# A change to a kernel

A Trainium2 kernel in Tile. Each change is traced through the code before it is run; then its result is given, and at the end why.

## The inputs

From the reference program:

~~~python
kernel_name = 'mk_gnn_preln_d1_gnn_r8_884bc8'
~~~

The reference program's inputs, by name, type and shape:

~~~text
x: float32 [12500, 128]
src: int32 [400000]
dst: int32 [400000]
edge_attr_32: float32 [400000, 32]
edge_weight1: float32 [400000, 1]
node_vec1: float32 [12500, 1]
L0_gnn_w_src: float32 [128, 128]
L0_gnn_b_src: float32 [128]
L0_gnn_w_dst: float32 [128, 128]
L0_gnn_fc_w1: float32 [32, 64]
L0_gnn_fc_b1: float32 [64]
L0_gnn_fc_w2: float32 [64, 64]
L0_gnn_fc_b2: float32 [64]
L0_gnn_fc_w3: float32 [64, 128]
L0_gnn_fc_b3: float32 [128]
L0_gnn_w_sep: float32 [128, 256]
L0_gnn_b_sep: float32 [256]
L0_gnn_alpha_dot: float32 [1, 8, 16]
L0_gnn_w_proj: float32 [128, 128]
L0_gnn_b_proj: float32 [128]
~~~

## The kernel

This version passes the check below. Parts that the changes do not touch are left out, as marked.

~~~python
from contextlib import ExitStack
import numpy as np
import concourse.bass as bass
import concourse.tile as tile
from concourse import mybir
from concourse.bass import ds
from concourse.masks import make_identity
from concourse._compat import with_exitstack
F32 = mybir.dt.float32
BF16 = mybir.dt.bfloat16
I32 = mybir.dt.int32
AF = mybir.ActivationFunctionType
ALU = mybir.AluOpType
AX = mybir.AxisListType
PSUM = bass.MemoryType.PSUM
DRAM = bass.MemoryType.DRAM
P = 128
C = 128
H = 8
RAD = 32
BANK = 512
FC = 64
ROW = C + H
RESTART = -(2.0**126)
SKIP = 2.0**20
LN_EPS = 1e-5
RP = 125
TPI = 125
SORT_T = 25
CH = 4
GRP = 16
T = 125
TS = 4
SEC = T * TS
W = 64
PR = 2 * SEC
MP = 8
MQ = 2 * MP
LAG = 12
@with_exitstack
def gnn_kernel(ctx: ExitStack, tc: tile.TileContext, a: dict, out: bass.AP):
    nc = tc.nc
    x, src, dst = a["x"], a["src"], a["dst"]
    ea, ew = a["edge_attr_32"], a["edge_weight1"]
    N, E = x.shape[0], src.shape[0]
    NB = -(-N // P)
    NT = E // P
    RC = E // RP
    NS = E // SEC
    NP = E // PR
    NM = NP // MP
    assert NT * P == E and RC * RP == E and NT % TPI == 0 and NT % SORT_T == 0
    assert NB <= P and N < SKIP and NP * PR == E and NM * MP == NP
    dram = ctx.enter_context(tc.tile_pool(name="dram", bufs=1, space=DRAM))
    const = ctx.enter_context(tc.tile_pool(name="const", bufs=1))
    t_src = dram.tile([N, C], F32, name="t_src")
    t_dst = dram.tile([N + W, C], F32, name="t_dst")
    agg = dram.tile([N + W, ROW], F32, name="agg")
    xb = dram.tile([N, C], F32, name="xb")
    win = dram.tile([NS * W, ROW], F32, name="win")
    ends_d = dram.tile([1, 2 * NS + 2], I32, name="ends_d")
    max_d = dram.tile([H, 2 * NS], F32, name="max_d")
    sc_d = [dram.tile([MP // 2, P, SEC], F32, name=f"sc_d{i}") for i in range(2)]
    dstp = dram.tile([E + 2, 1], I32, name="dstp")
    same = dram.tile([1, E + 1], BF16, name="same")
    src_s = dram.tile([E, 1], I32, name="src_s")
    ew_s = dram.tile([E, 1], F32, name="ew_s")
    ea_s = dram.tile([E, RAD], F32, name="ea_s")
    NF = N // P
    tail = N - NF * P
    assert NB == NF + 1
    XG = 14
# ... lines 73 to 76 left out
    Q = len(quads)
    def rows(t):
        return P if t < NF else tail
    def blocks(t0, t1):
        return [(P, t0, min(t1, NF))] * (t0 < NF) + [(tail, NF, NB)] * (t1 > NF)
    ident = const.tile([P, P], F32, name="ident")
    make_identity(nc, ident)
    eps = const.tile([P, 1], F32, name="eps")
    nc.vector.memset(eps, LN_EPS)
    ones = const.tile([P, P], F32, name="ones")
    nc.vector.memset(ones, 1.0)
    carry = const.tile([P, 3, 1], F32, name="carry")
    nc.vector.memset(carry, 0.0)
    bad = const.tile([1, 1], I32, name="bad")
    lane = const.tile([P, P], F32, name="lane")
    nc.gpsimd.iota(lane, pattern=[[1, P]], base=0, channel_multiplier=0,
                   allow_small_or_imprecise_dtypes=True)
    part = const.tile([P, 1], F32, name="part")
# ... lines 95 to 98 left out
    z = const.tile([RP, zc * ROW], F32, name="z")
    nc.gpsimd.memset(z, 0.0)
    base = const.tile([1, 2, NP], I32, name="base")
    dst_h = dst.rearrange("(k f e) -> f k e", f=2, e=SEC)
    def zero(i):
        av = agg[0:N, :].rearrange("(p t) c -> p (t c)", p=RP)
        nc.sync.dma_start(out=av[:, i * zc * ROW:(i + 1) * zc * ROW], in_=z)
        if i == 0:
            nc.sync.dma_start(out=agg[N:N + W, :], in_=z[:W, 0:ROW])
    NZ = N // RP // zc
    def mark():
        with tc.tile_pool(name="mark", bufs=1) as mp:
            cur = mp.tile([RP, RC], I32, name="cur")
            prev = mp.tile([RP, RC], I32, name="prev")
            nc.sync.dma_start(out=cur, in_=dstp[1:E + 1, :].rearrange("(p c) o -> p (c o)", p=RP))
            nc.sync.dma_start(out=prev, in_=dstp[0:E, :].rearrange("(p c) o -> p (c o)", p=RP))
            sm = mp.tile([RP, RC], BF16, name="sm")
            nc.vector.tensor_tensor(sm, prev, cur, op=ALU.not_equal)
            nc.vector.tensor_scalar(sm, sm, RESTART, None, op0=ALU.mult)
            nc.sync.dma_start(out=same[:, 0:E].rearrange("o (p c) -> (o p) c", p=RP), in_=sm)
    with tc.tile_pool(name="node", bufs=2) as np_, tc.tile_pool(name="node1", bufs=1) as n1, \
            tc.tile_pool(name="node_ps", bufs=2, space=PSUM) as nps, tc.manual_schedule():
        x_all = n1.tile([P, NB, C], F32, name="x_all")
        w_nodes = n1.tile([P, 2, C], F32, name="w_nodes")
        nc.scalar.dma_start(out=w_nodes[:, 0, :], in_=a["w_src"])
        nc.scalar.dma_start(out=w_nodes[:, 1, :], in_=a["w_dst"])
        for t0, t1 in groups:
            nc.sync.dma_start(out=x_all[:, t0:t1, :], in_=x_v[:, t0:t1, :])
        nc.sync.dma_start(out=x_all[:tail, NF, :], in_=x[NF * P:, :])
        w1b = const.tile([P, P], F32, name="w1b")
        nc.vector.memset(w1b, 0.0)
        w2b = const.tile([P, P], F32, name="w2b")
        w3b = const.tile([P, C], F32, name="w3b")
        b12 = const.tile([P, 2], F32, name="b12")
        CC = E // P
        cur = n1.tile([P, CC + 1], I32, name="cur")
        nc.vector.memset(cur[0:1, 0:1], -1)
        ends = n1.tile([100, 8, 2], I32, name="ends")
        eb = n1.tile([P, NS, 2], I32, name="eb")
        wt = {name: const.tile(shape, F32, name="c_" + name) for name, shape in (
# ... lines 139 to 142 left out
        def load_targets():
            nc.sync.dma_start(out=cur[:, 1:CC + 1], in_=dst.rearrange("(p c) -> p c", p=P))
            at = dst[CC - 1:CC]
            with nc.allow_non_contiguous_dma(reason="single targets"):
                nc.sync.dma_start(out=cur[1:P, 0:1], in_=bass.AP(at.tensor, at.offset, [[CC, P - 1], [1, 1]]))
                for f in range(2):
                    nc.sync.dma_start(out=base[:, f, :], in_=dst_h[f:f + 1, :, 0])
                at = dst[0:1]
                nc.sync.dma_start(out=ends, in_=bass.AP(
                    at.tensor, at.offset, [[8 * SEC, 100], [SEC, 8], [SEC - 1, 2]]))
# ... lines 153 to 170 left out
        mv = n1.tile([P, NB, 2], F32, name="mv")
        nc.vector.memset(mv, 1.0)
        rstd = n1.tile([P, NB], F32, name="rstd")
        shift = n1.tile([P, NB], F32, name="shift")
        hs, hTs = {}, {}
        G = 8
        def stats(t0, t1):
            for t in range(t0, t1):
                n = rows(t)
                st = np_.tile([P, nc.vector.BN_STATS_DIM], F32, name="st", bufs=4)
                nc.vector.bn_stats(st[:n], x_all[:n, t, :])
                nc.vector.bn_aggr(mv[:n, t, :], st[:n])
            s = slice(t0, t1)
            nc.scalar.activation(rstd[:, s], mv[:, s, 1], AF.Sqrt, bias=eps, scale=1.0)
            nc.vector.reciprocal(rstd[:, s], rstd[:, s])
            nc.vector.scalar_tensor_tensor(shift[:, s], mv[:, s, 0], -1.0, rstd[:, s],
                                           op0=ALU.mult, op1=ALU.mult)
        def norm(i):
            t0, t1 = quads[i]
            hs[i] = np_.tile([P, 4, C], F32, name="h", bufs=3)
            for t in range(t0, t1):
                n = rows(t)
                nc.scalar.activation(hs[i][:n, t - t0, :], x_all[:n, t, :], AF.Relu,
                                     bias=shift[:n, t:t + 1], scale=rstd[:n, t:t + 1])
        def turn(i):
            t0, t1 = quads[i]
            h = hs.pop(i)
            pt = nps.tile([P, 4, P], F32, name="pt")
            for t in range(t0, t1):
                n = rows(t)
                nc.tensor.transpose(pt[:, t - t0, :n], h[:n, t - t0, :], ident[:n, :n])
            hTs[i] = np_.tile([P, 4, P], F32, name="hT", bufs=3)
            w = (t1 - t0 - 1) * P + rows(t1 - 1)
            nc.vector.tensor_copy(hTs[i].rearrange("p u n -> p (u n)")[:, :w],
                                  pt.rearrange("p u n -> p (u n)")[:, :w])
        def products(i):
            t0, t1 = quads[i]
            hT = hTs.pop(i)
            ms = np_.tile([P, 2, 4, C], F32, name="ms", bufs=6)
            for v0 in range(t0, t1, 2):
                vs = range(v0, min(v0 + 2, t1))
                pm = nps.tile([P, 2, 2, C], F32, name="pm", bufs=4)
# ... lines 213 to 228 left out
        def fits():
            gt = n1.tile([P, CC], BF16, name="gt")
            nc.vector.tensor_tensor(gt, cur[:, 0:CC], cur[:, 1:CC + 1], op=ALU.is_gt)
            cnt = n1.tile([P, 2], F32, name="cnt")
            nc.vector.memset(cnt, 0.0)
            nc.vector.tensor_reduce(cnt[:, 0:1], gt, AX.X, ALU.add)
            span = n1.tile([100, 8], F32, name="span")
# ... lines 236 to 238 left out
            tot = nps.tile([1, 1], F32, name="tot", bufs=1)
# ... lines 240 to 244 left out
            none = n1.tile([1, 2], I32, name="none")
# ... lines 246 to 251 left out
        w_score = const.tile([C, C], F32, name="w_score")
        w_s = const.tile([C, 32], F32, name="w_s")
        b_s = const.tile([P, 1], F32, name="b_s")
        tgt = const.tile([P, NP], F32, name="tgt")
        far = const.tile([P, NS], BF16, name="far")
        v_out = const.tile([P, C], F32, name="v_out")
        def cuts():
            sm = n1.tile([P, CC], BF16, name="sm")
# ... lines 260 to 266 left out
            bvb = n1.tile([C, P], F32, name="bvb")
            nc.vector.tensor_copy(bvb, b_v.to_broadcast([C, P]))
            pv = nps.tile([P, 4, P], F32, name="pt")
            nc.tensor.matmul(pv[:, 0, :], bvb, w_proj, start=True, stop=True)
            nc.vector.tensor_copy(v_out, pv[:, 0, :])
            pb = nps.tile([P, 1], F32, name="pb", bufs=1)
# ... lines 273 to 302 left out
    def edges(src_r, ew_r, ea_t, key):
# ... lines 304 to 306 left out
        with tc.tile_pool(name=f"idx_{key}", bufs=1) as ip, \
                tc.tile_pool(name=f"ld_{key}", bufs=3) as lp, \
                tc.tile_pool(name=f"gt_{key}", bufs=6) as gp, \
                tc.tile_pool(name=f"sb_{key}", bufs=2) as sp, \
                tc.tile_pool(name=f"ps_{key}", bufs=2, space=PSUM) as pp, \
                tc.For_i(0, NT // TPI, 1, name=f"edges_{key}") as it:
            rows = ip.tile([TPI, 4, P], F32, name="rows")
            ri = ip.tile([TPI, 3, P], I32, name="ri")
# ... lines 315 to 319 left out
            go_on = ip.tile([TPI, P], F32, name="go_on")
# ... lines 321 to 323 left out
            cps = pp.tile([P, 4, P], F32, name="mlp")
            for k in range(4):
                nc.tensor.transpose(cps[:, k, :TPI], rows[:, k, :], ident[:TPI, :TPI])
            idx = ip.tile([P, 3, TPI], I32, name="idx")
            nc.vector.tensor_copy(idx, cps[:, 0:3, :TPI])
            wcol = ip.tile([P, TPI], F32, name="wcol")
            nc.vector.tensor_copy(wcol, cps[:, 3, :TPI])
            loaded = {}
            def loads(g):
                t0, n = g * GRP, min(GRP, TPI - g * GRP)
                e_t = lp.tile([P, GRP, RAD], F32, name="e_t")
                nc.sync.dma_start(out=e_t[:, :n, :], in_=ea_t[:, ds(it * TPI + t0, n), :])
                s_t = lp.tile([P, GRP * P], BF16, name="s_t")
                nc.scalar.dma_start(
                    out=s_t[:, :n * P],
                    in_=same[0:1, ds(it * (TPI * P) + t0 * P, n * P)].to_broadcast([P, n * P]))
                loaded[g] = (e_t, s_t)
            gathered = {}
            def gather(c):
                t0, n = chunks[c]
                gs = gp.tile([P, CH, C], F32, name="gs")
                gd = gp.tile([P, CH, C], F32, name="gd")
                for j in range(n):
                    for k, (g, table) in enumerate(((gs, t_src), (gd, t_dst))):
                        nc.gpsimd.indirect_dma_start(
                            out=g[:, j, :], out_offset=None, in_=table[:, :],
                            in_offset=bass.IndirectOffsetOnAxis(ap=idx[:, k, t0 + j:t0 + j + 1], axis=0))
                gathered[c] = (gs, gd)
            fronts = {}
            def front(c):
# ... lines 354 to 358 left out
                pe = pp.tile([RAD, CH * P], F32, name="mlp")
                for j in range(n):
                    nc.tensor.transpose(pe[:, j * P:(j + 1) * P], e_t[:, o + j, :], ident)
                eT = sp.tile([RAD, CH * P], F32, name="eT")
                nc.scalar.copy(eT[:, :w], pe[:, :w])
                p1 = pp.tile([FC, CH * P], F32, name="mlp")
                nc.tensor.matmul(p1[:, :w], w1, eT[:, :w], start=True, stop=True)
                h1 = sp.tile([FC, CH * P], F32, name="h1")
                nc.scalar.activation(h1[:, :w], p1[:, :w], AF.Silu, bias=b1, scale=1.0)
                dg = sp.tile([P, CH, P], F32, name="dg")
# ... lines 369 to 371 left out
                pm = pp.tile([P, CH * P], F32, name="msg")
# ... lines 373 to 377 left out
                p2 = pp.tile([FC, CH * P], F32, name="mlp")
                nc.tensor.matmul(p2[:, :w], w2, h1[:, :w], start=True, stop=True)
                h2 = sp.tile([FC, CH * P], F32, name="h2")
                nc.scalar.activation(h2[:, :w], p2[:, :w], AF.Silu, bias=b2, scale=1.0)
                p3 = pp.tile([C, CH * P], F32, name="mlp")
                nc.tensor.matmul(p3[:, :w], w3, h2[:, :w], start=True, stop=True)
                rad = sp.tile([C, CH * P], F32, name="rad")
                nc.scalar.activation(rad[:, :w], p3[:, :w], AF.Identity, bias=b3, scale=1.0)
                mT = sp.tile([C, CH * P], F32, name="mT", bufs=4)
                nc.vector.tensor_mul(mT[:, :w], pm[:, :w], rad[:, :w])
                pa = pp.tile([C, CH * P], F32, name="msg")
                nc.tensor.matmul(pa[:, :w], w_a, mT[:, :w], start=True, stop=True)
                al = sp.tile([C, CH * P], F32, name="al", bufs=4)
                nc.scalar.activation(al[:, :w], pa[:, :w], AF.Identity, bias=b_a, scale=1.0)
                sl = sp.tile([C, CH * P], F32, name="sl")
# ... lines 393 to 397 left out
            def scores(c):
# ... lines 399 to 403 left out
                S = pp.tile([C, CH * P], F32, name="sv")
                nc.tensor.matmul(S[:, :w], w_score, al[:, :w], start=True, stop=True)
                X = sp.tile([C, 3, CH * P + 1], F32, name="X", bufs=5)
# ... lines 407 to 413 left out
                ex = sp.tile([C, 2, CH * P], F32, name="ex", bufs=4)
# ... lines 415 to 421 left out
            def sums(c):
# ... lines 423 to 425 left out
                V = pp.tile([C, CH * P], F32, name="sv")
                nc.tensor.matmul(V[:, :w], w_v, mT[:, :w], start=True, stop=True)
                wv = sp.tile([C, CH * P], F32, name="wv")
# ... lines 429 to 440 left out
            def send(c):
                t0, n = chunks[c]
                X = states[c][0]
                ob = sp.tile([P, CH, ROW], F32, name="ob", bufs=3)
                for j0 in range(0, n, 2):
                    m = min(2, n - j0)
                    po = pp.tile([P, 2, ROW], F32, name="po")
# ... lines 448 to 460 left out
            NC = len(chunks)
# ... lines 462 to 485 left out
    def sort():
# ... lines 487 to 490 left out
        T = SORT_T
        with tc.tile_pool(name="so1", bufs=1) as k1, tc.tile_pool(name="so2", bufs=2) as k2, \
                tc.tile_pool(name="so_ps", bufs=1, space=PSUM) as kp:
            lane = k1.tile([P, P], F32, name="lane")
            nc.gpsimd.iota(lane, pattern=[[1, P]], base=0, channel_multiplier=0,
                           allow_small_or_imprecise_dtypes=True)
            part = k1.tile([P, 1], F32, name="part")
            nc.gpsimd.iota(part, pattern=[[0, 1]], base=0, channel_multiplier=1,
                           allow_small_or_imprecise_dtypes=True)
            below = k1.tile([P, P], F32, name="below")
            nc.vector.tensor_scalar(below, lane, part, None, op0=ALU.is_lt)
            above = k1.tile([P, P], F32, name="above")
            nc.vector.tensor_scalar(above, lane, part, None, op0=ALU.is_gt)
            place = k1.tile([P, NB], F32, name="place")
            nc.vector.memset(place, 0.0)
            def columns(it, more):
                ri = k2.tile([T, 2, P], I32, name="ri")
                nc.sync.dma_start(out=ri[:, 0, :], in_=dst_r[ds(it * T, T), :])
                lh = k2.tile([T, 2, P], I32, name="lh")
                nc.vector.tensor_scalar(lh[:, 0, :], ri[:, 0, :], P - 1, None, op0=ALU.bitwise_and)
                nc.vector.tensor_scalar(lh[:, 1, :], ri[:, 0, :], 7, None, op0=ALU.logical_shift_right)
                rows = k2.tile([T, 5, P], F32, name="rows")
                nc.vector.tensor_copy(rows[:, 0:2, :], lh)
                k = 2
                if more:
                    nc.sync.dma_start(out=ri[:, 1, :], in_=src_r[ds(it * T, T), :])
                    nc.sync.dma_start(out=rows[:, 4, :], in_=ew_r[ds(it * T, T), :])
                    nc.vector.tensor_copy(rows[:, 2:4, :], ri)
                    k = 5
                cp = kp.tile([P, 5, 32], F32, name="cp")
                for q in range(k):
                    nc.tensor.transpose(cp[:, q, :T], rows[:, q, :], ident[:T, :T])
                cols = k2.tile([P, 5, T], F32, name="cols")
                nc.vector.tensor_copy(cols[:, :k, :], cp[:, :k, :T])
                return cols
            def digits(cols, t):
                lo = k2.tile([P, P], F32, name="lo")
                nc.vector.tensor_scalar(lo, lane, cols[:, 0, t:t + 1], None, op0=ALU.is_equal)
                hi = k2.tile([P, NB], F32, name="hi")
                nc.vector.tensor_scalar(hi, lane[:, :NB], cols[:, 1, t:t + 1], None, op0=ALU.is_equal)
                return lo, hi
            with tc.For_i(0, NT // T, 1, name="count") as it:
                cols = columns(it, False)
                pc = kp.tile([P, NB], F32, name="pc")
                for t in range(T):
# ... lines 536 to 538 left out
            tot = kp.tile([P, NB], F32, name="pc")
            nc.tensor.matmul(tot, ones, place, start=True, stop=True)
            inc = k1.tile([P, NB], F32, name="inc")
            zer = k1.tile([P, NB], F32, name="zer")
            nc.vector.memset(zer, 0.0)
            nc.vector.tensor_tensor_scan(inc, tot, zer, 0.0, op0=ALU.add, op1=ALU.add)
            exc = k1.tile([P, NB], F32, name="exc")
            nc.vector.tensor_sub(exc, inc, tot)
            low = kp.tile([P, NB], F32, name="pg")
            nc.tensor.matmul(low, above, place, start=True, stop=True)
            nc.vector.tensor_add(place, low, exc)
            with tc.For_i(0, NT // T, 1, name="place") as it:
                cols = columns(it, True)
                ids = k2.tile([P, 2, T], I32, name="ids")
                nc.vector.tensor_copy(ids, cols[:, 2:4, :])
                e_t = k2.tile([P, T, RAD], F32, name="e_t")
                nc.sync.dma_start(out=e_t, in_=ea_t[:, ds(it * T, T), :])
                for t in range(T):
                    lo, hi = digits(cols, t)
                    lp = kp.tile([P, P], F32, name="lp")
                    nc.tensor.transpose(lp, lo, ident)
                    loT = k2.tile([P, P], F32, name="loT")
                    nc.vector.tensor_copy(loT, lp)
                    pg = kp.tile([P, NB], F32, name="pg")
                    nc.tensor.matmul(pg, loT, place, start=True, stop=True)
                    at = k2.tile([P, NB], F32, name="at")
                    nc.vector.tensor_mul(at, pg, hi)
                    base = k2.tile([P, 1], F32, name="base")
                    nc.vector.tensor_reduce(base, at, AX.X, ALU.add)
                    rp = kp.tile([P, P], F32, name="rp")
                    nc.tensor.transpose(rp, cols[:, 2, t:t + 1].to_broadcast([P, P]), ident)
                    eq = k2.tile([P, P], F32, name="eq")
                    nc.vector.scalar_tensor_tensor(eq, rp, cols[:, 2, t:t + 1], below,
                                                   op0=ALU.is_equal, op1=ALU.mult)
                    rank = k2.tile([P, 1], F32, name="rank")
                    nc.vector.tensor_reduce(rank, eq, AX.X, ALU.add)
                    pos = k2.tile([P, 2], I32, name="pos")
                    nc.vector.tensor_add(pos[:, 0:1], base, rank)
                    nc.vector.tensor_scalar(pos[:, 1:2], pos[:, 0:1], 1.0, None, op0=ALU.add)
                    pc = kp.tile([P, NB], F32, name="pc")
                    nc.tensor.matmul(pc, lo, hi, start=True, stop=True)
                    nc.vector.tensor_add(place, pc, place)
                    for table, row, q in ((ea_s, e_t[:, t, :], 0), (ew_s, cols[:, 4, t:t + 1], 0),
                                          (src_s, ids[:, 1, t:t + 1], 0), (dstp, ids[:, 0, t:t + 1], 1)):
                        nc.gpsimd.indirect_dma_start(
                            out=table[:, :], in_=row, in_offset=None,
                            out_offset=bass.IndirectOffsetOnAxis(ap=pos[:, q:q + 1], axis=0))
    def windows():
        src_t = src.rearrange("(t p) -> t p", p=T)
        dst_t = dst.rearrange("(t p) -> t p", p=T)
        ea_t = ea.rearrange("(k f p t) c -> k p f (t c)", f=2, p=T, t=TS)
        dst_p = dst.rearrange("(k f e) -> f k e", f=2, e=SEC)
        ew_p = ew.rearrange("(k e) o -> o k e", e=PR)
        with tc.tile_pool(name="wk2", bufs=2) as sp, tc.tile_pool(name="ps", bufs=1, space=PSUM) as pp, \
                tc.manual_schedule(), ExitStack() as held:
            lp = held.enter_context(tc.tile_pool(name="ld", bufs=2))
            prep, e_g, d_g, w_g, md, gath = {}, {}, {}, {}, {}, {}
            eTs, h1s, h2s, ohT, m3, mr, mTs, als, S_all, sms, Ps, Pem, pvx, ohs, accs, xs, Ms, pms = (
                {} for _ in range(18))
            def prep_load(u):
                t0 = u * P
                ri = lp.tile([P, 2, T], I32, name="ri")
                rb = lp.tile([P, 1], I32, name="rb")
                nc.sync.dma_start(out=ri[:, 0, :], in_=src_t[t0:t0 + P, :])
                nc.sync.dma_start(out=ri[:, 1, :], in_=dst_t[t0:t0 + P, :])
                at = dst_t[t0:t0 + P, 0:1]
                (step, _), *_ = at.ap
                at = bass.AP(at.tensor, at.offset, [[step * TS, P // TS], [0, TS], [1, 1]])
                with nc.allow_non_contiguous_dma(reason="a word per tile"):
                    nc.sync.dma_start(out=rb, in_=at)
                prep[u] = (ri, rb)
            def prep_make(u):
                ri, rb = prep[u]
                rows = lp.tile([P, 2, T], F32, name="rows", bufs=1)
                rf = lp.tile([P, 1], F32, name="rf", bufs=1)
                nc.vector.tensor_copy(rf, rb)
                nc.vector.tensor_copy(rows[:, 0, :], ri[:, 0, :])
                nc.vector.tensor_scalar(rows[:, 1, :], ri[:, 1, :], rf, None, op0=ALU.subtract)
                pt = pp.tile([T, 2, P], F32, name="misc")
                for j in range(2):
                    nc.tensor.transpose(pt[:, j, :], rows[:, j, :], ident)
                idx = lp.tile([T, P], I32, name="idx")
                nc.vector.tensor_copy(idx, pt[:, 0, :])
                loc = sp.tile([T, P], F32, name="loc", bufs=3)
                nc.vector.tensor_copy(loc, pt[:, 1, :])
                prep[u] = (idx, loc)
            def load_e(k):
                e_g[k] = lp.tile([T, 2, TS * RAD], F32, name="e_t", bufs=4)
                nc.scalar.dma_start(out=e_g[k], in_=ea_t[k])
            def load_d(g):
                d_g[g] = lp.tile([P, 2, SEC], I32, name="d_b")
                for f in range(2):
                    nc.sync.dma_start(
                        out=d_g[g][f * W:(f + 1) * W],
                        in_=dst_p[f:f + 1, 2 * g:2 * g + 2, :].to_broadcast([W, 2, SEC]))
            def load_w(k):
                w_g[k] = lp.tile([P, PR], F32, name="w_b", bufs=4)
                nc.sync.dma_start(out=w_g[k], in_=ew_p[:, k, :].to_broadcast([P, PR]))
            def load_md(k):
                md[k] = lp.tile([P, C], F32, name="md", bufs=5)
                at = [nc.sync.value_load(base[0:1, f, k:k + 1]) for f in range(2)]
                for f in range(2):
                    nc.sync.dma_start(out=md[k][f * W:(f + 1) * W, :], in_=t_dst[ds(at[f], W), :])
            def split_md(k, i):
                if i == 0:
                    m3[k] = lp.tile([P, 3, C], BF16, name="m3")
                    nc.scalar.copy(m3[k][:, 0, :], md[k])
                elif i == 1:
                    mr[k] = lp.tile([P, C], F32, name="mr")
                    nc.vector.tensor_sub(mr[k], md.pop(k), m3[k][:, 0, :])
                elif i == 2:
                    nc.scalar.copy(m3[k][:, 1, :], mr[k])
                else:
                    nc.vector.tensor_sub(m3[k][:, 2, :], mr.pop(k), m3[k][:, 1, :])
            def gather(k, f):
                gs = lp.tile([T, TS, C], F32, name=f"gs{f}", bufs=2)
                idx, _ = prep[k // 16]
                for j in range(TS):
                    t = k % 16 * 8 + f * TS + j
                    nc.gpsimd.indirect_dma_start(
                        out=gs[:, j, :], out_offset=None, in_=t_src[:, :],
                        in_offset=bass.IndirectOffsetOnAxis(ap=idx[:, t:t + 1], axis=0))
                gath[k, f] = gs
            def e_T(k):
                ev = e_g.pop(k)
                pe = pp.tile([P, 2, T], F32, name="m1")
                for g in range(2):
                    nc.tensor.transpose(pe[:, g, :], ev[:, g, :], ident[:T, :T])
                eTs[k] = sp.tile([P, 2 * T], F32, name="eT")
                nc.scalar.copy(eTs[k], pe.rearrange("p g e -> p (g e)"))
            def mlp1(k):
                p1 = pp.tile([P, 2, BANK], F32, name="p3")
                for q in range(2):
                    s = slice(q * 2 * RAD, (q + 1) * 2 * RAD)
                    nc.tensor.matmul(p1[:, q, 0:2 * T], w1b[s, :], eTs[k][s, :],
                                     start=True, stop=True)
                h1s[k] = sp.tile([P, SEC], F32, name="h1")
                nc.scalar.activation(h1s[k].rearrange("x (f p q) -> x q f p", f=2, q=2),
                                     p1[:, :, 0:2 * T].rearrange("x q (f p) -> x q f p", f=2),
                                     AF.Silu, bias=b12[:, 0:1], scale=1.0)
            def mlp2(k):
                p2 = pp.tile([P, 2, BANK], F32, name="p3")
                h1 = h1s.pop(k)
                for h in range(2):
                    s = slice(h * FC, (h + 1) * FC)
# ... lines 684 to 687 left out
                h2s[k] = sp.tile([P, SEC], F32, name="h2")
# ... lines 689 to 691 left out
            def one_hot_T(k):
                ohT[k] = sp.tile([P, SEC], BF16, name="ohT")
                nc.vector.tensor_scalar(ohT[k], d_g[k // 2][:, k % 2, :], tgt[:, k:k + 1], None,
                                        op0=ALU.is_equal)
            def mlp3(k):
                p3 = pp.tile([C, 2, BANK], F32, name="p3")
                for f in range(2):
                    s = slice(f * FC, (f + 1) * FC)
                    nc.tensor.matmul(p3[:, f, 0:SEC], w3b[s, :], h2s[k][s, :], start=True, stop=True)
                rad = sp.tile([C, PR], F32, name="rad", bufs=1)
                for f in range(2):
                    s = slice(f * SEC, (f + 1) * SEC)
                    nc.vector.scalar_tensor_tensor(rad[:, s], p3[:, f, 0:SEC], b3, w_g[k][:, s],
                                                   op0=ALU.add, op1=ALU.mult)
                return rad
            def sources(k, f):
                gs = gath.pop((k, f))
                pms[k, f] = pp.tile([C, SEC], F32, name=f"pm{f}")
                for t in range(TS):
                    nc.tensor.matmul(pms[k, f][:, t * T:(t + 1) * T], gs[:, t, :], ident[:T, :T],
                                     start=(t == 0), stop=False, is_transpose=True, skip_group_check=True)
            def message(k, rad):
                pm = [pms.pop((k, f)) for f in range(2)]
                for j in range(3):
                    for f in range(2):
                        s = slice(f * W, (f + 1) * W)
                        nc.tensor.matmul(pm[f], m3[k][s, j, :], ohT[k][s, :], start=False, stop=(j == 2),
                                         skip_group_check=True)
                mTs[k] = sp.tile([C, PR], F32, name="mT", bufs=LAG + 1)
                for f in range(2):
                    s = slice(f * SEC, (f + 1) * SEC)
                    nc.vector.scalar_tensor_tensor(mTs[k][:, s], pm[f], b_n, rad[:, s], op0=ALU.add, op1=ALU.mult)
            def alphas(k, f):
                pa = pp.tile([C, SEC], F32, name="pa")
                nc.tensor.matmul(pa, w_a, mTs[k][:, f * SEC:(f + 1) * SEC], start=True, stop=True)
                sl = sp.tile([C, SEC], F32, name="sl")
                nc.scalar.activation(sl, pa, AF.Silu, bias=b_a, scale=1.0)
                al = sp.tile([C, SEC], F32, name="al", bufs=6)
                nc.vector.scalar_tensor_tensor(al, pa, 0.25, sl, op0=ALU.mult, op1=ALU.add)
                als[2 * k + f] = al
            def scores(k):
                ps = pp.tile([P, SEC], F32, name="misc")
                for j in range(4):
                    nc.tensor.matmul(ps[32 * j:32 * j + 32, :], w_s, als.pop(2 * k - 2 + j),
                                     start=True, stop=True)
                Sp = sp.tile([P, SEC], F32, name="Sp")
# ... lines 738 to 740 left out
                if b == MP // 2 - 1:
                    S_all[m] = sp.tile([P, SEC], F32, name="S")
# ... lines 743 to 745 left out
            def load_sm(m):
                sms[m] = sp.tile([P, SEC + 1], BF16, name="sm")
                at = same[0:1, m * MQ * SEC:m * MQ * SEC + 1]
                at = bass.AP(at.tensor, at.offset, [[SEC, MQ], [0, H], [1, SEC + 1]])
                nc.sync.dma_start(out=sms[m], in_=at)
            def softmax_up(m):
                Ms[m] = sp.tile([P, 2, SEC], F32, name="M")
                nc.vector.tensor_tensor_scan(Ms[m][:, 0, :], sms[m][:, 0:SEC], S_all[m], RESTART,
                                             op0=ALU.add, op1=ALU.max)
            def softmax_down(m):
                M = Ms[m]
                nc.vector.tensor_tensor_scan(M[:, 1, ::-1], sms[m][:, SEC:0:-1], M[:, 0, ::-1], RESTART,
                                             op0=ALU.add, op1=ALU.max)
            def softmax_exp(m):
                M = Ms[m]
                nc.vector.tensor_sub(M[:, 0, :], S_all[m], M[:, 1, :])
                Ps[m] = sp.tile([P, SEC], F32, name="Pr", bufs=1)
                nc.scalar.activation(Ps[m], M[:, 0, :], AF.Exp)
                with nc.allow_non_contiguous_dma(reason="the maxima at the sections' ends"):
                    for e in range(2):
                        at = max_d[0:1, m * MQ * 2 + e:m * MQ * 2 + e + 1]
                        at = bass.AP(at.tensor, at.offset, [[2, MQ], [2 * NS, H], [1, 1]])
                        o = e * (SEC - 1)
                        nc.sync.dma_start(out=at, in_=M[:, 1, o:o + 1])
            def softmax_T(m):
                pt = pp.tile([T, TS, P], F32, name="misc")
                for t in range(TS):
                    nc.tensor.transpose(pt[:, t, :], Ps[m][:, t * T:(t + 1) * T], ident)
                Pem[m] = sp.tile([T, TS, MQ, H], F32, name="Pem")
                nc.scalar.copy(Pem[m].rearrange("p t q h -> p t (q h)"), pt)
            def weights(c):
                pvx[c] = sp.tile([T, 2, TS, ROW], F32, name="pvx")
                q = c % MP * 2
                for f in range(2):
                    nc.scalar.copy(pvx[c][:, f, :, C:ROW], Pem[c // MP][:, :, q + f, :])
            def one_hot(c):
                _, loc = prep[c // 16]
                ohs[c] = sp.tile([T, 8, W], F32, name="oh")
                t0 = c % 16 * 8
                nc.vector.tensor_tensor(
                    ohs[c][:, :, 0:W - 1], lane[:T, 0:W - 1].unsqueeze(1).to_broadcast([T, 8, W - 1]),
                    loc[:, t0:t0 + 8].unsqueeze(2).to_broadcast([T, 8, W - 1]), op=ALU.is_equal)
                nc.vector.tensor_tensor(
                    ohs[c][:, :, W - 1].rearrange("p (f t) -> p f t", f=2),
                    loc[:, t0:t0 + 8].rearrange("p (f t) -> p f t", f=2),
                    far[:T, 2 * c:2 * c + 2].unsqueeze(2).to_broadcast([T, 2, TS]), op=ALU.is_equal)
            def values(c, f):
                V = pp.tile([T, TS, C], F32, name="V") if c < NP - LAG else \
                    pp.tile([T, TS, C], F32, name=f"pm{f}")
                for t in range(TS):
                    o = f * SEC + t * T
                    nc.tensor.matmul(V[:, t, :], mTs[c][:, o:o + T], w_v, start=True, stop=True)
                q = c % MP * 2 + f
                nc.vector.tensor_mul(
                    pvx[c][:, f, :, 0:C].rearrange("p t (h k) -> p t h k", h=H),
                    V.rearrange("p t (h k) -> p t h k", h=H),
                    Pem[c // MP][:, :, q, :].unsqueeze(3).to_broadcast([T, TS, H, C // H]))
            def sums(c):
                acc = pp.tile([P, ROW], F32, name="misc")
                for t in range(TS):
                    for f in range(2):
                        nc.tensor.matmul(acc[f * W:(f + 1) * W, :], ohs[c][:, f * TS + t, :],
                                         pvx[c][:, f, t, :], start=(t == 0), stop=(t == TS - 1),
                                         skip_group_check=True)
                ob = sp.tile([P, ROW], F32, name="ob", bufs=3)
                nc.scalar.copy(ob, acc)
                accs[c] = ob
            def store_win(c):
                nc.sync.dma_start(out=win[c * P:(c + 1) * P, :], in_=accs[c])
            def store(c, f):
                at = nc.sync.value_load(base[0:1, f, c:c + 1])
                nc.sync.dma_start(out=agg[ds(at, W - 1), :], in_=accs[c][f * W:(f + 1) * W - 1, :])
            def load_x(i):
                xs[i] = lp.tile([P, 4, C], F32, name="xs")
                for n, t0, t1 in blocks(*quads[i]):
                    o = quads[i][0]
                    nc.sync.dma_start(out=xs[i][:n, t0 - o:t1 - o, :],
                                      in_=x_v[:, t0:t1, :] if n == P else x[NF * P:N, :].unsqueeze(1))
            def add_x(i):
                t = xs.pop(i)
                for n, t0, t1 in blocks(*quads[i]):
                    u = t[:n, t0 - quads[i][0]:t1 - quads[i][0], :]
                    nc.vector.tensor_tensor(u, u, b_out[:n].unsqueeze(1).to_broadcast([n, t1 - t0, C]), op=ALU.add)
                    nc.sync.dma_start(out=xb_v[:, t0:t1, :] if n == P else xb[NF * P:N, :].unsqueeze(1), in_=u)
            def has(k):
                return 0 <= k < NP
# ... lines 832 to 916 left out
            cp = held.enter_context(tc.tile_pool(name="cm", bufs=1))
            NE = 2 * NS
            NA = NE // (4 * P) * 4 * P
            NC = -(-NE // P)
            differ = cp.tile([P, NE + 1], BF16, name="differ")
            cuts = cp.tile([P, NE], BF16, name="cuts")
            mx = cp.tile([P, NE], F32, name="mx")
            up = cp.tile([P, NE + 1], F32, name="up")
            de = cp.tile([P, NE], F32, name="de")
            rn = cp.tile([P, NE], F32, name="rn")
            obs = cp.tile([P, NC, ROW], F32, name="obs")
            ids = cp.tile([P, NC], I32, name="ids")
            rows_w = win.rearrange("(s w) c -> s w c", w=W)
            rrs, nodes, tots = {}, {}, {"n": rn}
            def ends_load():
                nodes[0] = cp.tile([P, NE + 2], I32, name="node")
                nc.sync.dma_start(out=nodes[0], in_=ends_d[0:1, :].to_broadcast([P, NE + 2]))
                nodes[1] = cp.tile([NC, 2, P], I32, name="to")
                nc.vector.memset(nodes[1], -1)
                for j in range(2):
                    nc.sync.dma_start(out=nodes[1][0:NC - 1, j, :], in_=ends_d[:, 1 + j:1 + j + (NC - 1) * P]
                                      .rearrange("o (g p) -> (o g) p", p=P))
                    nc.sync.dma_start(out=nodes[1][NC - 1:NC, j, 0:NE - (NC - 1) * P],
                                      in_=ends_d[:, 1 + j + (NC - 1) * P:1 + j + NE])
            def maxima_load(e0, e1):
                at = max_d[0:1, e0:e0 + 1]
                nc.sync.dma_start(out=mx[:, e0:e1], in_=bass.AP(
                    at.tensor, at.offset, [[NE, H], [0, C // H], [1, e1 - e0]]))
            def rows_load(g):
                rrs[g] = cp.tile([P, 4, ROW], F32, name="rr", bufs=2)
                q = P // 2
                for i in range(2):
                    nc.sync.dma_start(
                        out=rrs[g][i * q:(i + 1) * q], in_=rows_w[g * 4 * q:(g + 1) * 4 * q, i * (W - 1), :]
                        .rearrange("(j p) c -> p j c", j=4))
            def marks():
                nc.vector.tensor_tensor(differ, nodes[0][:, 1:NE + 2], nodes[0][:, 0:NE + 1], op=ALU.not_equal)
                nc.vector.tensor_scalar(cuts, differ[:, 0:NE], RESTART, None, op0=ALU.mult)
                nc.vector.memset(up[:, 0:1], 0.0)
                nc.gpsimd.memset(obs[:, :, C:ROW], 1.0)
                tots["d"] = cp.tile([P, NE], F32, name="node")
            def places():
                on = cp.tile([NC, P], F32, name="on")
                to = nodes[1]
                nc.vector.tensor_tensor(on, to[:, 0, :], to[:, 1, :], op=ALU.is_equal)
                nc.vector.scalar_tensor_tensor(on, on, SKIP, to[:, 0, :], op0=ALU.mult, op1=ALU.add)
                pt = pp.tile([P, NC], F32, name="m1")
                nc.tensor.transpose(pt, on, ident[:NC, :NC])
                nc.vector.tensor_copy(ids, pt)
            def maxima(e0, e1):
                nc.vector.tensor_tensor_scan(up[:, 1 + e0:1 + e1], cuts[:, e0:e1], mx[:, e0:e1],
                                             up[:, e0:e0 + 1] if e0 else RESTART, op0=ALU.add, op1=ALU.max)
            def factors(e0, e1):
                e = slice(e0, e1)
                nc.vector.tensor_add(de[:, e], up[:, e0:e1], cuts[:, e])
                nc.vector.tensor_sub(de[:, e], de[:, e], up[:, 1 + e0:1 + e1])
                nc.scalar.activation(de[:, e], de[:, e], AF.Exp)
                nc.vector.tensor_sub(mx[:, e], mx[:, e], up[:, 1 + e0:1 + e1])
                nc.scalar.activation(mx[:, e], mx[:, e], AF.Exp)
                nc.vector.tensor_mul(mx[:, e0 + 1:e1:2], mx[:, e0 + 1:e1:2], differ[:, e0 + 1:e1:2])
            def columns(g):
                pt = pp.tile([P, 2, 4, P], F32, name="p3")
                rx = cp.tile([P, 4, C], F32, name="rx")
# ... lines 980 to 985 left out
                for k, r in enumerate(tots.values()):
                    nc.vector.tensor_mul(
                        r[:, e].rearrange("p (j s i) -> p j i s", j=4, i=2),
                        pt[:, k].rearrange("p j (i s) -> p j i s", i=2),
                        mx[:, e].rearrange("p (j s i) -> p j i s", j=4, i=2))
            def totals(e0, e1):
                for r in tots.values():
                    nc.vector.tensor_tensor_scan(r[:, e0:e1], de[:, e0:e1], r[:, e0:e1],
                                                 r[:, e0 - 1:e0] if e0 else 0.0, op0=ALU.mult, op1=ALU.add)
            def quotients(e0, e1):
                e = slice(e0, e1)
                nc.vector.tensor_scalar(de[:, e], tots["d"][:, e], 1e-16, None, op0=ALU.add)
                nc.vector.reciprocal(de[:, e], de[:, e])
                nc.vector.tensor_mul(mx[:, e], rn[:, e], de[:, e])
            def back(g0, g1):
                pt = pp.tile([P, 4, P], F32, name="pa")
                w = min(P, NE - (g1 - 1) * P)
                for g in range(g0, g1):
                    nc.tensor.transpose(pt[:w, g - g0, :], mx[:, g * P:g * P + w], ident)
                nc.scalar.copy(obs[:w, g0:g1, 0:C], pt[:w, 0:g1 - g0, :])
            def scatter(g):
                w = min(P, NE - g * P)
                st = nc.gpsimd.indirect_dma_start(
                    out=agg[0:N, :], in_=obs[:w, g, :], in_offset=None,
                    out_offset=bass.IndirectOffsetOnAxis(ap=ids[:w, g:g + 1], axis=0),
                    bounds_check=N - 1, oob_is_err=False)
                tc.declare_no_dep(st.ins, group="combined", reason="each node's row is written once")
                tc.add_to_no_dep_group("combined", st.ins)
# ... lines 1014 to 1034 left out
            rb = cp.tile([2 * q, ROW], F32, name="rb")
            for i in range(2):
                nc.sync.dma_start(out=rb[i * q:(i + 1) * q, :], in_=rows_w[NS - q:NS, i * (W - 1), :])
            pt = pp.tile([P, 2, 2 * q], F32, name="misc")
            nc.tensor.transpose(pt[:, 0, :], rb[:, 0:C], ident[:2 * q, :2 * q])
            rx = cp.tile([2 * q, C], F32, name="rbx")
# ... lines 1041 to 1054 left out
    with fit.Else():
        for i in range(NZ):
            zero(i)
        with tc.tile_pool(name="none", bufs=1) as op:
            none = op.tile([1, 1], I32, name="none")
# ... lines 1060 to 1062 left out
        with tc.tile_pool(name="bias", bufs=1) as op:
            bias = op.tile([RP, C], F32, name="bias")
            nc.sync.dma_start(out=bias, in_=a["b_src"].to_broadcast([RP, C]))
            td = op.tile([RP, N // RP, C], F32, name="td")
# ... lines 1067 to 1070 left out
            xt = op.tile([RP, N // RP, C], F32, name="xt")
# ... lines 1072 to 1078 left out
    with tc.tile_pool(name="fin", bufs=3) as fp, tc.tile_pool(name="fin1", bufs=1) as f1, \
            tc.tile_pool(name="fin_ps", bufs=3, space=PSUM) as fps, tc.manual_schedule():
        x_all = f1.tile([P, NB, C], F32, name="x_fin")
        agg_v = agg[0:NF * P, :].rearrange("(p t) c -> p t c", t=NF)
        out_v = out[0:NF * P, :].rearrange("(p t) c -> p t c", t=NF)
        for t0, t1 in groups:
            nc.scalar.dma_start(out=x_all[:, t0:t1, :], in_=xb_v[:, t0:t1, :])
        nc.scalar.dma_start(out=x_all[:tail, NF, :], in_=xb[NF * P:N, :])
        gs, qs, qTs, has = {}, {}, {}, {}
        XQ = 12
        starts = list(range(0, NB, XQ))
        def load_g(i):
            gs[i] = fp.tile([P, XQ, ROW], F32, name="g", bufs=4)
            for n, t0, t1 in blocks(starts[i], min(starts[i] + XQ, NB)):
                o = starts[i]
                nc.sync.dma_start(out=gs[i][:n, t0 - o:t1 - o, :],
                                  in_=agg_v[:, t0:t1, :] if n == P else agg[NF * P:N, :].unsqueeze(1))
        def quotients(i):
            r = fp.tile([P, XQ, H], F32, name="r")
            has[i] = fp.tile([P, XQ], F32, name="has")
            qs[i] = fp.tile([P, XQ, C], F32, name="q")
# ... lines 1100 to 1110 left out
        def turn(i):
            t0, t1 = quads[i]
            q, o = qs[t0 // XQ], t0 // XQ * XQ
            pt = fps.tile([P, 4, P], F32, name="pt")
            for t in range(t0, t1):
                n = rows(t)
                nc.tensor.transpose(pt[:, t - t0, :n], q[:n, t - o, :], ident[:n, :n])
            w = (t1 - t0 - 1) * P + rows(t1 - 1)
            qTs[i] = fp.tile([P, 4, P], F32, name="qT")
            nc.scalar.copy(qTs[i].rearrange("p u n -> p (u n)")[:, :w], pt.rearrange("p u n -> p (u n)")[:, :w])
        def finish(i):
            t0, t1 = quads[i]
            qT = qTs.pop(i)
            py = fps.tile([P, 4, C], F32, name="py")
# ... lines 1125 to 1136 left out
        NG = len(starts)
# ... lines 1138 to 1149 left out
def kernel(**inputs):
    import concourse.bacc as _bacc
    from concourse.bass_utils import run_bass_kernel_spmd as _run
    def rows(v):
        return np.ascontiguousarray(v)
    g = {k.removeprefix("L0_gnn_"): np.asarray(v) for k, v in inputs.items()}
# ... lines 1156 to 1173 left out
    for name, v in given.items():
        arrays[f"in_{name}"] = rows(v)
        aps[name] = nc.dram_tensor(f"in_{name}", v.shape, mybir.dt.from_np(v.dtype), kind="ExternalInput").ap()
    out = nc.dram_tensor("out", g["x"].shape, F32, kind="ExternalOutput").ap()
# ... lines 1178 to 1181 left out
~~~

## The check

Each version is built for the chip and then run in the instruction-level simulator with its race detector on. The run must end, and the outputs must be finite and agree with the reference within bounds. A version can fail by a data race, a semaphore race, a deadlock, NaN or inf, wrong values, a read of memory that it has not written, or a refusal by the build. The simulator fills memory that was never written with NaN and refuses most reads of bytes that still belong to an earlier tile. Tile gives a tile its slot at its first write; tiles of one tag take their slots in the order in which the code first writes them, while other ready work may be reordered; a deadlock over slots is found when the kernel is built.

## Change 1, to the kernel above

~~~diff
--- before.py
+++ after.py
@@ -584,7 +584,7 @@
                             out=table[:, :], in_=row, in_offset=None,
                             out_offset=bass.IndirectOffsetOnAxis(ap=pos[:, q:q + 1], axis=0))
     def windows():
-        src_t = src.rearrange("(t p) -> t p", p=T)
+        src_t = src.rearrange("(t p) -> t p", p=P)
         dst_t = dst.rearrange("(t p) -> t p", p=T)
         ea_t = ea.rearrange("(k f p t) c -> k p f (t c)", f=2, p=T, t=TS)
         dst_p = dst.rearrange("(k f e) -> f k e", f=2, e=SEC)
@@ -597,10 +597,10 @@
                 {} for _ in range(18))
             def prep_load(u):
                 t0 = u * P
-                ri = lp.tile([P, 2, T], I32, name="ri")
+                ri = lp.tile([P, 2, P], I32, name="ri")
                 rb = lp.tile([P, 1], I32, name="rb")
-                nc.sync.dma_start(out=ri[:, 0, :], in_=src_t[t0:t0 + P, :])
-                nc.sync.dma_start(out=ri[:, 1, :], in_=dst_t[t0:t0 + P, :])
+                nc.sync.dma_start(out=ri[:T, 0, :], in_=src_t[u * T:(u + 1) * T, :])
+                nc.sync.dma_start(out=ri[:, 1, 0:T], in_=dst_t[t0:t0 + P, :])
                 at = dst_t[t0:t0 + P, 0:1]
                 (step, _), *_ = at.ap
                 at = bass.AP(at.tensor, at.offset, [[step * TS, P // TS], [0, TS], [1, 1]])
@@ -609,18 +609,18 @@
                 prep[u] = (ri, rb)
             def prep_make(u):
                 ri, rb = prep[u]
-                rows = lp.tile([P, 2, T], F32, name="rows", bufs=1)
+                rows = lp.tile([P, 2, P], F32, name="rows", bufs=1)
                 rf = lp.tile([P, 1], F32, name="rf", bufs=1)
                 nc.vector.tensor_copy(rf, rb)
-                nc.vector.tensor_copy(rows[:, 0, :], ri[:, 0, :])
-                nc.vector.tensor_scalar(rows[:, 1, :], ri[:, 1, :], rf, None, op0=ALU.subtract)
-                pt = pp.tile([T, 2, P], F32, name="misc")
-                for j in range(2):
-                    nc.tensor.transpose(pt[:, j, :], rows[:, j, :], ident)
-                idx = lp.tile([T, P], I32, name="idx")
-                nc.vector.tensor_copy(idx, pt[:, 0, :])
+                nc.vector.tensor_copy(rows[:T, 0, :], ri[:T, 0, :])
+                nc.vector.tensor_scalar(rows[:, 1, 0:T], ri[:, 1, 0:T], rf, None, op0=ALU.subtract)
+                pt = pp.tile([P, 2, P], F32, name="misc")
+                nc.tensor.transpose(pt[:, 0, 0:T], rows[:T, 0, :], ident[:T, :T])
+                nc.tensor.transpose(pt[:T, 1, :], rows[:, 1, 0:T], ident)
+                idx = lp.tile([P, T], I32, name="idx")
+                nc.vector.tensor_copy(idx, pt[:, 0, 0:T])
                 loc = sp.tile([T, P], F32, name="loc", bufs=3)
-                nc.vector.tensor_copy(loc, pt[:, 1, :])
+                nc.vector.tensor_copy(loc, pt[:T, 1, :])
                 prep[u] = (idx, loc)
             def load_e(k):
                 e_g[k] = lp.tile([T, 2, TS * RAD], F32, name="e_t", bufs=4)
@@ -651,14 +651,16 @@
                 else:
                     nc.vector.tensor_sub(m3[k][:, 2, :], mr.pop(k), m3[k][:, 1, :])
             def gather(k, f):
-                gs = lp.tile([T, TS, C], F32, name=f"gs{f}", bufs=2)
-                idx, _ = prep[k // 16]
-                for j in range(TS):
-                    t = k % 16 * 8 + f * TS + j
+                gs = lp.tile([P, TS, C], F32, name=f"gs{f}", bufs=3)
+                u = k // 16
+                idx, _ = prep[u]
+                e0 = (k % 16 * 2 + f) * SEC
+                t0 = -(-e0 // P)
+                for t in range(t0, (e0 + SEC - 1) // P + 1):
                     nc.gpsimd.indirect_dma_start(
-                        out=gs[:, j, :], out_offset=None, in_=t_src[:, :],
+                        out=gs[:, t - t0, :], out_offset=None, in_=t_src[:, :],
                         in_offset=bass.IndirectOffsetOnAxis(ap=idx[:, t:t + 1], axis=0))
-                gath[k, f] = gs
+                    gath[u, t] = gs[:, t - t0, :]
             def e_T(k):
                 ev = e_g.pop(k)
                 pe = pp.tile([P, 2, T], F32, name="m1")
@@ -705,11 +707,18 @@
                                                    op0=ALU.add, op1=ALU.mult)
                 return rad
             def sources(k, f):
-                gs = gath.pop((k, f))
                 pms[k, f] = pp.tile([C, SEC], F32, name=f"pm{f}")
-                for t in range(TS):
-                    nc.tensor.matmul(pms[k, f][:, t * T:(t + 1) * T], gs[:, t, :], ident[:T, :T],
-                                     start=(t == 0), stop=False, is_transpose=True, skip_group_check=True)
+                e0 = (k % 16 * 2 + f) * SEC
+                e1 = e0 + SEC
+                for t in range(e0 // P, (e1 - 1) // P + 1):
+                    a, b = max(e0, t * P), min(e1, (t + 1) * P)
+                    n = b - t * P
+                    if a == t * P:
+                        nc.tensor.matmul(pms[k, f][:, a - e0:b - e0], gath[k // 16, t][:n], ident[:n, :n],
+                                         start=(a == e0), stop=False, is_transpose=True, skip_group_check=True)
+                    else:
+                        nc.tensor.matmul(pms[k, f][:, 0:b - e0], gath[k // 16, t], ident[:, a - t * P:P],
+                                         start=True, stop=False, skip_group_check=True)
             def message(k, rad):
                 pm = [pms.pop((k, f)) for f in range(2)]
                 for j in range(3):
~~~

### Trace

1. The hunks, in the diff's order.
- `src_t` now has rows of 128 edges; `dst_t` keeps rows of 125.
- `prep_load`: `ri` becomes [128, 2, 128] I32; sources go to `ri[:125, 0, :]`, targets to `ri[:, 1, 0:125]`.
- `prep_make`: `rows` becomes [128, 2, 128]; `pt` (tag `misc`) [128, 2, 128]; two transposes of different shape; `idx` becomes [128, 125].
- `gather`: `gs` is [128, 4, 128], bufs 2 to 3; tiles of 128 edges; `gath` keyed by `(u, t)`, never popped.
- `sources`: pieces of 128-edge tiles are written into `pm0`/`pm1`, by a transpose or by a plain matmul against identity columns.

2. Do both views cover the same edges? Group u is 16 pairs of 1000 edges, 16000. Sources: 125 rows × 128 = 16000, from u × 16000. Targets: 128 × 125 = 16000. They agree. `NT % TPI == 0` makes E a multiple of 16000, so the last group's slice stays inside `src_t`.

3. `prep_make`: is anything unwritten read? `ri[:T, 0, :]` and `ri[:, 1, 0:T]` are read exactly as loaded. The first transpose takes [125, 128] with `ident[:125, :125]` and writes `pt[:, 0, 0:125]`, [128, 125]. The second takes [128, 125] and writes `pt[:125, 1, :]`. `idx` and `loc` copy just those regions. `pt` is 1024 bytes, one bank; the second transpose clears bits, not data, and nothing accumulates here. So `idx[p, t]` is the source of edge 128t + p in the group.

4. `gather` by hand, with section s = k % 16 × 2 + f and e0 = 500s.
- s=0: t0=0, last 499//128=3: tiles 0–3.
- s=1: t0=ceil(500/128)=4, last 999//128=7: tiles 4–7.
- s=9: e0=4500, t0=36, last 4999//128=39: four tiles.
- s=10: e0=5000, t0=40, last 5499//128=42: three tiles.
- s=31: e0=15500, t0=122, last 15999//128=124: three tiles.
Tile starts within 500 edges number at most four, so `t - t0` ≤ 3 fits `TS`. The highest column is 124, inside `idx`. Each tile 0–124 is gathered once, all 128 rows. An unfilled slot 3 never enters `gath` and is never read.

5. `sources` by hand.
- s=0: t=0,1,2 write columns 0:128, 128:256, 256:384; t=3 has b=500, n=116, columns 384:500. `start` holds only at t=0.
- s=1: t=3, a=500≠384, the else branch: b=512, output columns 0:12, `ident[:, 116:128]`, 12 columns. This gives rows 116–127 of tile 3 transposed, edges 500–511. Then t=4,5,6 write 12:140, 140:268, 268:396; t=7 has b=1000, n=104, columns 396:500.
- s=31: t=121, a−15488=12, b=15616, 116 columns, `ident[:, 12:128]` is 116 wide; t=122–124 write 116:244, 244:372, 372:500.
500s is a multiple of 128 only when 32 divides s, so only s=0 opens with a transpose. In the else branch b is always the tile's end, as 500 exceeds 128, so both widths match. Columns 0:500 are covered once each.

6. Are the written-bits right? The Trainium skill, "PSUM — Partial Sum Buffer", states that a first matmul clears the bits of the whole bank on the quadrants written, that later ones overwrite where the bit is clear, and that an fp32 transpose sets its bits. The first piece of every section has `start=True` and writes 128 partitions. The later pieces use disjoint columns and overwrite. `message` then adds with `start=False` onto 500 set columns. The tile is 2000 bytes, one bank. The page's warning on paired slots concerns 1- and 2-byte transposes; these are fp32.

7. Are the new operands legal? The plain matmul has stationary [128, 128] fp32 in SBUF from partition 0, moving [128, w] fp32 from partition 0, output in PSUM. The transposes contract over n rows from partition 0 with a square identity. Every width is 500s or 128t apart, a multiple of 4, so PSUM offsets are 16-byte multiples. The operand types equal those of `nc.tensor.matmul(pa, w_a, mTs[k]...)`. Multiplying by one-hot columns adds zeros to a single product; the other rows are gathered `t_src` rows, finite like those the section uses. On the engine, matmuls complete in program order, as the Trainium skill, "TensorE: Matmul & The Clock Gate", states; all pieces start at row 0, so there is no different row tile among them.

8. Is the shared tile present when read? `sources(k, 1)` reads the last tile of `gather(k, 0)`; `sources(k, 0)` reads the last tile of `gather(k-1, 1)`, except at k % 16 = 0, where s=0 needs nothing earlier. Both come from earlier sections. The lines that order these calls, `step`, are left out. By the printed lines, the old `gath.pop((k, f))` required each gather to be traced before its `sources`, and the new reads add only earlier sections. Tile tracks the extra read through the tile, so it is ordered after the gather and before the slot's release.

9. Can slots deadlock? `gs1` of pair k now lives until `sources(k+1, 0)`; `gs0` of pair k until `sources(k, 1)`. With two slots, the old gather k+2 needed `sources(k, f)` done. With three, `gather(k+3, 1)` needs `sources(k+1, 0)`, which of the gathers needs only `gather(k+1, 0)` and `gather(k, 1)`, both earlier on the GpSimd queue. The lifetime grows by at most one pair and the slots by one, so the distance is what it was. `idx` keeps two slots and the same readers.

10. Space. Each `gs` slot stays 2048 bytes per partition; two more slots add 4096. Unpadded, `ri` grows 24 bytes and `rows` 24; `idx` shrinks from 512 to 500. PSUM: `misc` still holds larger tiles, `pm` unchanged. The total cannot be formed, since several tiles are left out; growth is about 4 KiB.

11. Removed block: the pop and old loop carried no explicit waits. `loc`, `rb` and `one_hot` keep the 125-edge layout, and `pm` columns remain in edge order within a section.

12. Weighing. No fault is certain on any schedule. Possible ones rank: a refusal for the 4 KiB of SBUF or for the mixed group, then a slot deadlock in the omitted ordering. The riskiest new access is the read of the previous section's `gs` tile in the else branch; `bufs=3` closes its slot lifetime and `start=True` there closes the bits. The forecast is a pass.

Verdict before the run: it passes the check (chance of passing: 80 in 100).

### Result

The version failed with a data race.

~~~text
PsumBankConflict: PSUM bank conflict (core 0): PE WRITE(pm1_1580) and the earlier PE WRITE(pm1_1580) both use PSUM bank 5, partitions 0-31, and nothing orders them: the earlier instruction is PE instruction #302 and engine PE is only synchronized with PE instructions through #289. PSUM collision: two Tensor Engine matmuls from different row tiles (stationary operands at SBUF partitions 0 and 64, tiling mode 64x128) write the same PSUM bank quadrant (partitions 0-127 and 0-127) without ordering. The PE array runs different row tiles of one tiling mode concurrently; on trn2 this is NRT error 1004 (PSUM_COLLISION) at 4 or more fp32 columns per matmul and silently wrong sums at 1-2 columns.
Prior Instruction I-1585 :  PE Matmult wait:S[DMASW7_49]>=48 out=[dt.float32@pm1_1580_set+444:[[500, 128], [1, 56]]] in=[dt.float32@ident_74_set:[[128, 56], [1, 56]], dt.float32@gs1_1369_set+384:[[512, 56], [1, 128]]] start_tensor_calc=False stop_tensor_calc=False is_transpose=True tile_size=(64, 128) tile_position=(0, 0) 
Current Instruction I-1600 :  PE Matmult out=[dt.float32@pm1_1580_set:[[500, 128], [1, 500]]] in=[dt.bfloat16@ohT_1545_set+32000:[[500, 64], [1, 500]], dt.bfloat16@m3_1461_set+24576:[[384, 64], [1, 128]]] start_tensor_calc=False stop_tensor_calc=False tile_size=(64, 128) tile_position=(64, 0) ldweights=False 
~~~

## Trying a fix

The message names two PE writes to `pm1_1580`: I-1585, a transpose of 56 `gs1` rows at tile position (0, 0), and I-1600, `message`'s `ohT`/`m3` matmul at (64, 0), both of tile size (64, 128). In `sources`, s=5 has e0=2500; its last tile t=23 starts at 2944, so n=56 and the output column is 444, as printed. `gath[k // 16, t][:n]` with n of at most 64 therefore takes a 64-row tile at row 0, while `message` reads `s` from partition 64 for f=1. Queue order does not order different row tiles of one tiling mode in one bank quadrant. Step 7 compared only the pieces with each other. The old 125-row transposes spanned the array. A repair must keep every piece at 128 rows: select columns of the identity instead of rows of the tile, for every short piece.

~~~diff
--- before.py
+++ after.py
@@ -713,11 +713,11 @@
                 for t in range(e0 // P, (e1 - 1) // P + 1):
                     a, b = max(e0, t * P), min(e1, (t + 1) * P)
-                    n = b - t * P
-                    if a == t * P:
-                        nc.tensor.matmul(pms[k, f][:, a - e0:b - e0], gath[k // 16, t][:n], ident[:n, :n],
+                    if b - a == P:
+                        nc.tensor.matmul(pms[k, f][:, a - e0:b - e0], gath[k // 16, t], ident,
                                          start=(a == e0), stop=False, is_transpose=True, skip_group_check=True)
                     else:
-                        nc.tensor.matmul(pms[k, f][:, 0:b - e0], gath[k // 16, t], ident[:, a - t * P:P],
-                                         start=True, stop=False, skip_group_check=True)
+                        nc.tensor.matmul(pms[k, f][:, a - e0:b - e0], gath[k // 16, t],
+                                         ident[:, a - t * P:b - t * P],
+                                         start=(a == e0), stop=False, skip_group_check=True)
             def message(k, rad):
                 pm = [pms.pop((k, f)) for f in range(2)]
~~~

Every piece now contracts over 128 rows, so no 64-row piece can run beside the matmul at partition 64. Widths still match: both sides span b - a columns, and `start` holds only for the first piece. The full tile was gathered, so no unwritten row enters the zero products. No slot or byte is added. The remaining risk is a later fault that this stop hid, such as the order of gathers in left-out lines; a pass is likely. Chance of passing: 87 in 100.

The patched version passed the check.

The run confirms the cure: with 128-row pieces no 64-row tile meets `message`, though no chip ran it. "Must keep every piece at 128 rows" is too strong: the kernel before the change passed with 125-row transposes beside the same `message`, and, if the left-out lines take the pairs in order, the failing run passed sections 1 and 3, whose last pieces had 104 and 80 rows in `pm1`. Last pieces of 65 to 127 rows thus give up `is_transpose` needlessly, as far as these runs show. "n of at most 64" is shown only for 56; tile sizes for 32 and 8 rows were not shown.

## Why change 1 failed

The rule comes from the message and from the Trainium skill, "PSUM — Partial Sum Buffer": different row tiles of one tiling mode collide in one bank × quadrant. The chip is exposed too, with error 1004 at this width where the two writes overlap (not run). Before the change `message` was the same, but the transposes contracted 125 rows, too many for a 64-row tile.

The trace in hindsight. Step 7 left out a writer: "all pieces start at row 0, so there is no different row tile among them" holds for the pieces, but the other writer of that PSUM tile is `message`, which step 6 visited only for the written-bits.

Step 7 also took completion in program order as protection. The TensorE page it cited says that matmuls in different row groups run concurrently.

Step 5 ran sections 0, 1 and 31, whose last pieces have 116, 104 and 128 rows, and listed no other section's last piece. From section 0 on, the last n falls by 12 per section and first drops to 64 or below at section 5, an odd section and so in `pm1`.

The counts in steps 2 to 5 and 10 hold. Step 12's "No fault is certain on any schedule" inherited the miss. The patched version keeps the 128-edge gathers, the three `gs` slots and the reads across sections that steps 8 and 9 traced.

To carry over. When a change alters the contraction length of a matmul or transpose, list every length it takes. For those of 64 rows or fewer, check each other TensorE writer of the same PSUM bank and quadrant, if only queue order stands between the two, for a row tile of the same tiling mode at a different start partition.
